# MoE tail reworked: token id and routing weight travel with each sorted row, expert outputs stay in SBUF, and results are scatter-added into the output

A Trainium2 kernel in raw Bass, reviewed for correctness before it was run.

## The reference

~~~python
import numpy as np
import jax
import jax.numpy as jnp
def _softmax(x, axis=-1):
    return jax.nn.softmax(x, axis=axis)
def _gelu(x):
    return jax.nn.gelu(x, approximate=True)
def _silu(x):
    return jax.nn.silu(x)
def _sigmoid(x):
    return jax.nn.sigmoid(x)
def _layernorm(x, axis=-1, eps=1e-05):
    m = jnp.mean(x, axis=axis, keepdims=True)
    v = jnp.var(x, axis=axis, keepdims=True)
    return (x - m) / jnp.sqrt(v + eps)
def _scatter_add(tgt, idx, src, axis=0):
    return tgt.at[idx].add(src)
def _segment_sum(src, seg, n):
    return jax.ops.segment_sum(src, seg, n)
kernel_name = 'mk_adj_ffn_d1_adj_r2_495cfe'
def setup_inputs(seed: int=0):
    np.random.seed(seed)
    _w = jnp.asarray
    def _rec_inputs():
        import jax
        import jax.numpy as jnp
        _gk = jax.random.key(seed)
        x = 4.136e-05 + 0.9999 * jax.random.normal(jax.random.fold_in(_gk, 1), (2048, 256), jnp.float32)
        _a = jax.random.bernoulli(jax.random.fold_in(_gk, 2), 0.00195312, (2048, 2048))
        _a = jnp.logical_or(_a, jnp.swapaxes(_a, -1, -2))
        _af = _a.astype(jnp.float32)
        adj = _af
        return (x, adj)
    x, adj = _rec_inputs()
    def _L0_gnn_setup():
        import jax, jax.numpy as jnp
        import numpy as np
        N = 8192
        D_IN = 256
        D_OUT = 256
        AVG_DEG = 32.0
        key = jax.random.key(seed)
        k1, k2, k3, k4 = jax.random.split(key, 4)
        p = AVG_DEG / N
        adjacency = (jax.random.uniform(k1, (N, N)) < p).astype(jnp.float32)
        adjacency = jnp.maximum(adjacency, adjacency.T)
        node_degree = jnp.sum(adjacency, axis=1, keepdims=True) + 1.0
        x = jax.random.normal(k2, (N, D_IN), dtype=jnp.float32)
        W = jax.random.normal(k3, (D_IN, D_OUT), dtype=jnp.float32) * (1.0 / np.sqrt(D_IN))
        b = jax.random.normal(k4, (D_OUT,), dtype=jnp.float32) * 0.01
        return {'x': x, 'adjacency': adjacency, 'node_degree': node_degree, 'W': W, 'b': b}
    _L0_gnn_all = _L0_gnn_setup()
    _L0_gnn_in = {k: v for k, v in _L0_gnn_all.items() if k in ('W', 'b')}
    del _L0_gnn_all
    def _L0_ffn_setup():
        import jax, jax.numpy as jnp
        import numpy as np
        E = 8
        K = 1
        D = 256
        I = 1024
        B, T = (2, 1024)
        key = jax.random.key(seed)
        ks = jax.random.split(key, 7)
        s = 0.02
        x = jax.random.normal(ks[0], (B, T, D), jnp.float32)
        gate_w = jax.random.normal(ks[1], (E, D), jnp.float32) * s
        w1 = jax.random.normal(ks[2], (E, I, D), jnp.float32) * s
        w2 = jax.random.normal(ks[3], (E, D, I), jnp.float32) * s
        w3 = jax.random.normal(ks[4], (E, I, D), jnp.float32) * s
        sw1 = jax.random.normal(ks[5], (I, D), jnp.float32) * s
        sw2 = jax.random.normal(ks[6], (D, I), jnp.float32) * s
        return {'x': x, 'gate_w': gate_w, 'w1': w1, 'w2': w2, 'w3': w3, 'sw1': sw1, 'sw2': sw2}
    _L0_ffn_all = _L0_ffn_setup()
    _L0_ffn_in = {k: v for k, v in _L0_ffn_all.items() if k in ('gate_w', 'w1', 'w2', 'w3', 'sw1', 'sw2')}
    del _L0_ffn_all
    return {'x': x, 'adj': adj, 'L0_gnn_W': _L0_gnn_in['W'], 'L0_gnn_b': _L0_gnn_in['b'], 'L0_ffn_gate_w': _L0_ffn_in['gate_w'], 'L0_ffn_w1': _L0_ffn_in['w1'], 'L0_ffn_w2': _L0_ffn_in['w2'], 'L0_ffn_w3': _L0_ffn_in['w3'], 'L0_ffn_sw1': _L0_ffn_in['sw1'], 'L0_ffn_sw2': _L0_ffn_in['sw2']}
def reference(x, adj, L0_gnn_W, L0_gnn_b, L0_ffn_gate_w, L0_ffn_w1, L0_ffn_w2, L0_ffn_w3, L0_ffn_sw1, L0_ffn_sw2):
    import jax
    import jax.numpy as jnp
    def _L0_gnn_ref(x, adjacency, node_degree, W, b):
        import jax, jax.numpy as jnp
        import numpy as np
        N = 8192
        D_IN = 256
        D_OUT = 256
        AVG_DEG = 32.0
        n = adjacency.shape[0]
        a_hat = adjacency + jnp.eye(n, dtype=adjacency.dtype)
        dinv = jax.lax.rsqrt(node_degree)
        a_norm = dinv * a_hat * dinv
        pooled = a_norm @ x + x
        return jax.nn.relu(pooled @ W + b)
    def _L0_ffn_ref(x, gate_w, w1, w2, w3, sw1, sw2):
        import jax, jax.numpy as jnp
        import numpy as np
        E = 8
        K = 1
        D = 256
        I = 1024
        B, T = (2, 1024)
        xf = x.reshape(-1, D)
        logits = xf @ gate_w.T
        wts, idx = jax.lax.top_k(logits, K)
        wts = jax.nn.softmax(wts, axis=-1)
        comb = jnp.einsum('nke,nk->ne', jax.nn.one_hot(idx, E, dtype=xf.dtype), wts)
        h = jax.nn.silu(jnp.einsum('nd,eid->nei', xf, w1)) * jnp.einsum('nd,eid->nei', xf, w3)
        y = jnp.einsum('nei,edi->nd', h * comb[:, :, None], w2)
        y = y + jax.nn.gelu(xf @ sw1.T, approximate=False) @ sw2.T
        return y.reshape(x.shape)
    deg = jnp.maximum((adj != 0).astype(jnp.float32).sum(-1), 1.0)
    x = x + _L0_gnn_ref(_layernorm(x, axis=-1), adj, deg[..., None], L0_gnn_W, L0_gnn_b)
    x = x + _L0_ffn_ref(_layernorm(x, axis=-1)[None], L0_ffn_gate_w, L0_ffn_w1, L0_ffn_w2, L0_ffn_w3, L0_ffn_sw1, L0_ffn_sw2)[0]
    return x
_drawn_inputs = setup_inputs
def setup_inputs(seed=0):
    import zlib
    import numpy as np
    out = dict(_drawn_inputs(seed))
    spreads = {}
    factors = {'L0_gnn_b': 8.0}
    for name, (base, spread) in spreads.items():
        noise = np.random.default_rng([zlib.crc32(name.encode()), seed]).standard_normal(out[name].shape)
        drawn = base * np.exp(spread * noise) if base else spread * noise
        out[name] = jnp.asarray(drawn.astype(out[name].dtype))
    for name, factor in factors.items():
        out[name] = (out[name] * factor).astype(out[name].dtype)
    return out
~~~

## The kernel before

This version passed the check below.

Parts that the change does not touch are left out, as marked.

~~~python
from contextlib import ExitStack
import concourse.bass as bass
from concourse import mybir
F32 = mybir.dt.float32
F32R = mybir.dt.float32r
BF16 = mybir.dt.bfloat16
I32 = mybir.dt.int32
U32 = mybir.dt.uint32
ALU = mybir.AluOpType
ACT = mybir.ActivationFunctionType
AX_X = mybir.AxisListType.X
P = 128
BANK = 512
EPS = 1e-5
def gnn_moe(nc, x_in, adj_t, w_in, b_in, gate_t, experts, sw1_t, sw2_t, out):
    N, D = x_in.shape
    E = gate_t.shape[1]
    I = sw1_t.shape[1]
    NT = N // P
    KD = D // P
    NI = I // P
    QT = BANK // P
    NQ = NT // QT
    CJ = 2
    NC = NT // CJ
    RAW = 4
    TURN = NT - 4
    AR = 4
    HALF = 2 * P
    NB = 2 * NQ * NI
    STEPS = NT + E - 1
    WCOL = experts.shape[2]
    W2AT = 2 * KD * I
    EC = 12
    ECW = WCOL // EC
    ER = 4
    EP = [0, W2AT // 4, W2AT, WCOL]
    EUP = W2AT // ECW
    IH = I // BANK
    assert KD == 2 and IH == 2 and NT == NQ * QT and RAW % 2 == 0 and NC % RAW == 0
    sorted_x = nc.dram_tensor("sorted_x", (STEPS * P, D), F32, kind="Internal").ap()
    sorted_y = nc.dram_tensor("sorted_y", (STEPS * P, D), F32, kind="Internal").ap()
    base = (nc.sbuf_base + 31) // 32 * 32
    top = [base]
    size = {F32: 4, F32R: 4, BF16: 2, I32: 4, U32: 4}
    def place(name, shape, dtype, at=None):
        n = size[dtype]
        for k in shape[1:]:
            n *= k
        n = (n + 31) // 32 * 32
        where = top if at is None else at
        t = nc.alloc_sbuf_tensor_at(name, shape, dtype, offset=where[0])
        where[0] += n
        assert where[0] <= nc.sbuf_usable_end, (name, where[0])
        return t
    resid = place("resid", [P, NT, D], F32)
    norm = place("norm", [P, NT, D], F32)
    xfT_hi = place("xfT_hi", [P, 2, KD, BANK], F32R)
    xfT_lo = place("xfT_lo", [P, 2, KD, BANK], F32R)
    gel = place("gel", [P, 2, HALF], F32)
    gel_hi = place("gel_hi", [P, 2, HALF], F32R)
    gel_lo = place("gel_lo", [P, 2, HALF], F32R)
    xs = place("xs", [P, 2, D], F32)
    xsT_hi = place("xsT_hi", [P, KD, P], F32R)
    xsT_lo = place("xsT_lo", [P, KD, P], F32R)
    ident = place("ident", [P, P], F32)
# ... lines 67 to 93 left out
    r_e = place("r_e", [P, E, NT], F32)
    r_s = place("r_s", [P, STEPS, E], F32)
    pos_f = place("pos_f", [P, NT], F32)
    pos = place("pos", [P, NT], U32)
    step_f = place("step_f", [P, STEPS], F32)
    step_chunks = place("step_chunks", [P, STEPS], I32)
    step_i = place("step_i", [P, STEPS], I32)
    step_slot = place("step_slot", [P, STEPS], I32)
    end_i = place("end_i", [P, E], I32)
    wt_d = place("wt_d", [P, NT], F32)
    wt_e = place("wt_e", [P, NT], F32)
    wt_r = place("wt_r", [P, NT], F32)
    wt = place("wt", [P, NT], F32)
    sw_at = [top[0]]
    sw1_hi = place("sw1_hi", [P, KD, I], F32R)
    sw1_lo = place("sw1_lo", [P, KD, I], F32R)
    sw2_r = place("sw2_r", [P, NI, 2, D], F32R)
    sil = place("sil", [P, I], F32, sw_at)
    hid = place("hid", [P, I], F32, sw_at)
    hidT_hi = place("hidT_hi", [P, NI, P], F32R, sw_at)
    hidT_lo = place("hidT_lo", [P, NI, P], F32R, sw_at)
    ysb = place("ysb", [P, 2, D], F32, sw_at)
    assert sw_at[0] <= top[0]
    zero_at = [top[0]]
    eraw = place("eraw", [P, ER, ECW], F32)
    zeros = place("zeros", [P, D], F32, zero_at)
    front = [top[0]]
    ering = place("ering", [P, 2, 2, WCOL], F32R)
    zz = place("zz", [P, NT, 2, D], F32R, front)
    araw = place("araw", [P, RAW, CJ, BANK], F32, front)
    a_hi = place("a_hi", [P, AR, BANK], F32R, front)
    a_lo = place("a_lo", [P, AR, BANK], F32R, front)
    sw1_raw = place("sw1_raw", [P, KD, I], F32, front)
    sw2_raw = place("sw2_raw", [P, NI, D], F32, front)
    w_raw = place("w_raw", [P, KD, D], F32, front)
    w_hi = place("w_hi", [P, KD, D], F32R, front)
# ... lines 130 to 132 left out
    xnT_hi = place("xnT_hi", [P, 2, KD, P], F32R, front)
    xnT_lo = place("xnT_lo", [P, 2, KD, P], F32R, front)
    agg = place("agg", [P, QT, D], F32, agg_at)
    count = place("count", [P, 2, CJ, BANK], BF16, front)
    assert front[0] <= top[0], (front[0], top[0])
    LAST = (NQ - 2) * 2 * NI
    STD_AT, XF_AT, GATE_AT, RANKS_AT = 6, 10, 12, 15
    with ExitStack() as ctx:
        bank = [ctx.enter_context(nc.psum_tensor(f"bank{i}", [P, BANK], F32)) for i in range(8)]
        def xf_bank(q, b):
            return bank[(0 if q == NQ - 1 else 4) + b]
        def logit_bank(q, b):
            return bank[(0 if q == NQ - 1 else 6) + b]
        def shared_bank(hq, k):
            return bank[(2 if hq > 2 * (NQ - 2) and hq % 2 else 6) + k]
        def sem(name):
            return ctx.enter_context(nc.semaphore(name))
# ... lines 150 to 203 left out
        elo_ok = sem("elo_ok")
        xs_loaded = [sem(f"xs_loaded{s}") for s in range(2)]
        xsT_ps = sem("xsT_ps")
        xsT_hi_ok = sem("xsT_hi_ok")
        xsT_lo_ok = sem("xsT_lo_ok")
        up_ps = sem("up_ps")
        silu_ok = sem("silu_ok")
        hid_ok = sem("hid_ok")
        hidT_ps = sem("hidT_ps")
        hidT_hi_ok = sem("hidT_hi_ok")
        hidT_lo_ok = sem("hidT_lo_ok")
        steps_done = sem("steps_done")
        y_copied = sem("y_copied")
        y_ok = sem("y_ok")
        y_stored = [sem(f"y_stored{s}") for s in range(2)]
        gathered = [sem(f"gathered{q}") for q in range(NQ)]
        out_ok = sem("out_ok")
        out_stored = sem("out_stored")
        def acc(it):
            return bank[it]
        def two_tiles(xfT, q, b):
            return xfT[:, q % 2, :, b * HALF:(b + 1) * HALF].rearrange("p k (t n) -> p t k n", t=2)
        block = ctx.enter_context(nc.Block())
        @block.sync
        def _(sp):
            for g in range(NQ):
                sp.dma_start(resid[:, g * QT:(g + 1) * QT, :],
                             x_in[g * QT * P:(g + 1) * QT * P, :].rearrange("(t p) d -> p t d", p=P)
                             ).then_inc(x_loaded[g], 16)
            def chunk(q, c, n):
                if n is not None:
                    sp.wait_ge(adj_lo_ok, (n - RAW + 1) * CJ)
                    sp.wait_ge(adj_counted, (n - RAW + 1) * CJ)
                src = adj_t[c * CJ * P:(c + 1) * CJ * P, bass.ds(q * BANK, BANK)]
                sp.dma_start(araw[:, c % RAW, :, :], src.rearrange("(j p) i -> p j i", p=P)
                             ).then_inc(adj_loaded[c % RAW], 16)
            for c in range(NC):
                chunk(0, c, c if c >= RAW else None)
            with sp.Fori(1, NQ) as q:
                for c in range(NC):
                    chunk(q, c, q * NC + c)
            sp.wait_ge(pad_zeroed, 16)
            for e in range(E):
                for c in range(EC):
                    n = e * EC + c
                    if n >= ER:
                        sp.wait_ge(elo_ok, n - ER + 1)
                    sp.dma_start(eraw[:, c % ER, :], experts[e, :, c * ECW:(c + 1) * ECW]
                                 ).then_inc(eraw_loaded[c % ER], 16)
            for q in range(NQ):
                sp.wait_ge(out_ok, QT * (q + 1))
                sp.dma_start(out[q * QT * P:(q + 1) * QT * P, :].rearrange("(t p) d -> p t d", p=P),
                             resid[:, q * QT:(q + 1) * QT, :]).then_inc(out_stored, 16)
            sp.wait_ge(out_stored, 16 * NQ)
        @block.gpsimd
        def _(pool):
            selfs = [0]
            def then_wait(ins):
                selfs[0] += 1
                ins.then_inc(pool_self, 1)
                pool.wait_ge(pool_self, selfs[0])
            then_wait(pool.memset(ident[:], 0.0))
            pool.affine_select(out=ident[:], in_=ident[:], compare_op=ALU.not_equal, fill=1.0, base=0,
                               pattern=[[-1, P]], channel_multiplier=1).then_inc(consts, 1)
            pool.memset(zeros[:], 0.0).then_inc(consts, 1)
            then_wait(pool.memset(ones[:], 1.0))
            pool.affine_select(out=before[:], in_=ones[:], compare_op=ALU.is_gt, fill=0.0, base=0,
                               pattern=[[1, P]], channel_multiplier=-1).then_inc(consts, 1)
            then_wait(pool.memset(upto[:], 1.0))
            pool.affine_select(out=upto[:], in_=upto[:], compare_op=ALU.is_ge, fill=0.0, base=0,
                               pattern=[[1, E], [-1, E]], channel_multiplier=0).then_inc(consts, 1)
            pool.iota(e_less[:], pattern=[[0, NT], [1, E]], base=-E, channel_multiplier=0,
                      allow_small_or_imprecise_dtypes=True).then_inc(consts, 1)
            pool.iota(k128[:], pattern=[[0, E], [P, NT]], base=0, channel_multiplier=0,
                      allow_small_or_imprecise_dtypes=True).then_inc(consts, 1)
            pool.iota(s_iota[:], pattern=[[1, STEPS], [0, E]], base=0, channel_multiplier=0,
                      allow_small_or_imprecise_dtypes=True).then_inc(consts, 1)
            def adj_lows(q, first, last):
                for j in range(first, last):
# ... lines 283 to 287 left out
            def first_lows():
                pool.wait_ge(bias_loaded, 16)
                for t in range(NT):
                    adj_low(t % (RAW * CJ), t)
                    pool.wait_ge(z_copied, t + 1)
                    pool.tensor_tensor(norm[:, t, :], norm[:, t, :], bias[:], ALU.add).then_inc(bias_added, 1)
            def shared_lows(first, n):
                with pool.Fori(0, n // 2) as m:
# ... lines 296 to 299 left out
            def expert_high(e, slot, h):
                src = experts[bass.ds(e, 1), :, :].rearrange("a p n -> (a p) n")
                pool.dma_start(ering[:, slot, 0, EP[h]:EP[h + 1]], src[:, EP[h]:EP[h + 1]]
                               ).then_inc(ehi_loaded[h], 16)
            def expert(e, slot, last=None):
                if last is not None:
                    pool.wait_ge(xsT_ps, last)
# ... lines 307 to 321 left out
            for q in range(1, NQ):
                adj_lows(q, AR, NT)
                shared_lows((q - 1) * 2 * NI, NI)
                if q < NQ - 1:
                    adj_lows(q + 1, 0, AR)
                    shared_lows((q - 1) * 2 * NI + NI, NI)
            pool.wait_ge(agg_free, NT)
            for h in range(3):
                expert_high(0, 0, h)
            shared_lows((2 * NQ - 3) * NI, NI)
            pool.wait_ge(pad_zeroed, 16)
            pool.wait_ge(routed, 2)
            for t in range(NT):
                pool.indirect_dma_start(out=sorted_x, out_offset=bass.IndirectOffsetOnAxis(ap=pos[:, t:t + 1], axis=0),
                                        in_=norm[:, t, :], in_offset=None).then_inc(scattered, 16)
            pool.wait_ge(elo_ok, EC)
            expert(1, 1)
            with pool.Fori(1, E // 2) as pair:
                for u in range(2):
                    last = pool.value_load(end_i[0:1, bass.ds(pair * 2 + (u - 2), 1)], min_val=1, max_val=STEPS + 1)
                    expert(pair * 2 + u, u, last)
            for s in range(2):
                pool.wait_ge(y_stored[s], 16 * ((STEPS + 1 - s) // 2))
            for t in range(NT):
                pool.indirect_dma_start(out=norm[:, t, :], out_offset=None, in_=sorted_y,
                                        in_offset=bass.IndirectOffsetOnAxis(ap=pos[:, t:t + 1], axis=0)
                                        ).then_inc(gathered[t // QT], 16)
        @block.scalar
        def _(act):
            act.dma_start(bias[:], b_in.rearrange("(a d) -> a d", a=1).partition_broadcast(P)
                          ).then_inc(bias_loaded, 16)
            act.dma_start(w_raw[:], w_in.rearrange("(k p) n -> p k n", p=P)).then_inc(w_loaded, 16)
            act.dma_start(gate_raw[:], gate_t.rearrange("(k p) n -> p k n", p=P)).then_inc(gate_loaded, 16)
# ... lines 355 to 359 left out
            def xn_high(t):
# ... lines 361 to 363 left out
                act.activation(xnT_hi[:, t % 2], bank[4 + t % 2][:, 0:D].rearrange("p (k n) -> p k n", k=KD),
                               ACT.Copy).then_inc(xnT_hi_ok, 1)
            def z_high(t):
                act.wait_ge(z_ps, t + 1)
                act.activation(zz[:, t, 0, :], bank[6 + t % 2][:, 0:D], ACT.Copy).then_inc(z_hi_ok, 1)
                act.activation(norm[:, t, :], bank[6 + t % 2][:, 0:D], ACT.Copy).then_inc(z_copied, 1)
            def adj_high(u, loads, used):
                act.wait_ge(adj_loaded[u // CJ], loads * 16)
                if used is not None:
                    act.wait_ge(agg_tile, used)
                act.activation(a_hi[:, u % AR, :], araw[:, u // CJ, u % CJ, :], ACT.Copy).then_inc(adj_hi_ok, 1)
            act.wait_ge(dve_consts, 1)
            stds(0)
            act.wait_ge(consts, 1)
            act.activation(ident_r[:], ident[:], ACT.Copy).then_inc(split_hi, 1)
            act.wait_ge(w_loaded, 16)
            act.activation(w_hi[:], w_raw[:], ACT.Copy).then_inc(split_hi, 1)
            xn_high(0)
            act.wait_ge(consts, 2)
            act.dma_start(sorted_x.rearrange("(s p) d -> p s d", p=P),
                          zeros[:, :].rearrange("p (a d) -> p a d", a=1).to_broadcast([P, STEPS, D])
                          ).then_inc(pad_zeroed, 16)
            for t in range(NT):
                if t + 1 < NT:
                    xn_high(t + 1)
                if t % QT == 2 and t // QT + 1 < NQ:
                    stds(t // QT + 1)
                adj_high(t % (RAW * CJ), t // (RAW * CJ) + 1, t - AR + 1 if t >= AR else None)
                z_high(t)
            def adj_highs(q, first, last):
# ... lines 394 to 396 left out
            def copy_sums(q):
                act.wait_ge(agg_sum, q + 1)
                for it in range(QT):
                    act.activation(agg[:, it, :], acc(it)[:, 0:D], ACT.Copy).then_inc(agg_copied, 1)
            def xfT_highs(q):
                for b in range(2):
                    act.wait_ge(xfT_ps, 2 * q + b + 1)
                    act.activation(two_tiles(xfT_hi, q, b),
                                   xf_bank(q, b)[:, :].rearrange("p (t k n) -> p t k n", t=2, k=KD),
                                   ACT.Copy).then_inc(xfT_hi_ok, 1)
            def shared_blocks(first, n):
                def one(u, m, early):
                    act.wait_ge(sh_ps, m + 1)
# ... lines 410 to 413 left out
                    if not early:
                        act.wait_ge(sh_used, m - 1)
                    act.activation(gel_hi[:, u, :], gel[:, u, :], ACT.Copy).then_inc(sh_hi, 1)
                skip = 2 if first == 0 else 0
                for m in range(skip):
# ... lines 419 to 422 left out
            def split_shared():
                act.wait_ge(gate_loaded, 16)
                act.wait_ge(dve_consts, 2)
                act.activation(gate_r[:, :, 0:E], gate_raw[:], ACT.Copy).then_inc(split_hi, 1)
                act.wait_ge(shared_loaded, 32)
                act.activation(sw1_hi[:], sw1_raw[:], ACT.Copy).then_inc(split_hi, 1)
                act.activation(sw2_r[:, :, 0, :], sw2_raw[:], ACT.Copy).then_inc(split_hi, 1)
            adj_highs(1, 0, AR)
            copy_sums(0)
            for q in range(1, NQ):
# ... lines 433 to 440 left out
                if q < NQ - 1:
                    shared_blocks((q - 1) * 2 * NI, NI)
                    adj_highs(q + 1, 0, AR)
                    shared_blocks((q - 1) * 2 * NI + NI, NI)
            shared_blocks(LAST, STD_AT)
            stds(2 * NQ - 1)
            shared_blocks(LAST + STD_AT, XF_AT - STD_AT)
            xfT_highs(NQ - 1)
            shared_blocks(LAST + XF_AT, 4 * NI - XF_AT)
            act.wait_ge(top1_ok, 1)
            act.activation(wt_e[:], wt_d[:], ACT.Exp).then_inc(exp_ok, 1)
            def load_rows(s, u, dep):
                if dep is not None:
                    act.wait_ge(xsT_ps, dep)
                act.dma_start(xs[:, u, :], sorted_x[bass.ds(s * P, P), :]).then_inc(xs_loaded[u], 16)
            def rows_high(n):
                act.wait_ge(xsT_ps, n)
                act.activation(xsT_hi[:], bank[7][:, 0:D].rearrange("p (k n) -> p k n", k=KD), ACT.Copy
                               ).then_inc(xsT_hi_ok, 1)
            def silus(s):
                for h in range(IH):
                    act.wait_ge(up_ps, s * IH + (h + 1))
                    act.activation(sil[:, h * BANK:(h + 1) * BANK], bank[h][:, :], ACT.Silu).then_inc(silu_ok, 1)
            def y_copy(s, u, reuse):
                act.wait_ge(steps_done, s + 2)
                if reuse is not None:
                    act.wait_ge(y_stored[u], reuse * 16)
                act.activation(ysb[:, u, :], bank[6][:, 0:D], ACT.Copy).then_inc(y_copied, 1)
            def hid_highs(s):
                for h in range(IH):
                    act.wait_ge(hidT_ps, s * IH + (h + 1))
                    act.activation(hidT_hi[:, h * 4:(h + 1) * 4, :],
                                   bank[4 + h][:, :].rearrange("p (k n) -> p k n", n=P), ACT.Copy
                                   ).then_inc(hidT_hi_ok, 1)
            def y_store(s, u):
                act.wait_ge(y_ok, s + 1)
                act.dma_start(sorted_y[bass.ds(s * P, P), :], ysb[:, u, :]).then_inc(y_stored[u], 16)
            def step(s, u, i):
                if not isinstance(s, int) or s + 2 < STEPS:
                    load_rows(s + 2, 1 - u, s + 1)
                silus(s)
                if not isinstance(s, int) or s + 1 < STEPS:
                    rows_high(s + 2)
                y_copy(s - 1, u, None if isinstance(i, int) and i == 0 else i)
                hid_highs(s)
                y_store(s - 1, u)
            act.wait_ge(scattered, 16 * NT)
            load_rows(0, 0, None)
            load_rows(1, 1, None)
            rows_high(1)
            load_rows(2, 0, 1)
            silus(0)
            rows_high(2)
            hid_highs(0)
            for u in range(2):
                step(1 + u, u, 0)
            with act.Fori(1, (STEPS - 3) // 2) as i:
                for u in range(2):
                    step(i * 2 + (1 + u), u, i)
            for u in range(2):
                step(STEPS - 2 + u, u, (STEPS - 3) // 2)
            y_copy(STEPS - 1, 0, (STEPS - 1) // 2)
            y_store(STEPS - 1, 0)
        @block.vector
        def _(dve):
            selfs = [0]
            def chained(ins):
                selfs[0] += 1
                ins.then_inc(dve_self, 1)
# ... lines 510 to 524 left out
            def normalize(k, tiles_of):
# ... lines 526 to 528 left out
                for i, t in enumerate(tiles_of):
                    dve.tensor_scalar(norm[:, t, :], resid[:, t, :], mv[:, i, 0:1], rstd[:, i:i + 1],
                                      ALU.subtract, ALU.mult).then_inc(ln_ready, 1)
            def group(q):
                return range(q * QT, (q + 1) * QT)
            def xn_low(t):
# ... lines 535 to 542 left out
            def count_chunk(q, r, loads, n, first):
                dve.wait_ge(adj_loaded[r], loads * 16)
                into = count[:, q % 2, :, :]
                if first:
                    dve.tensor_scalar(into, araw[:, r, :, :], 0.0, None, ALU.not_equal).then_inc(adj_counted, CJ)
                else:
                    dve.wait_ge(adj_counted, n * CJ)
# ... lines 550 to 588 left out
            def inverse_degree(q):
                dve.wait_ge(deg_ps, q + 1)
                chained(dve.tensor_scalar(deg[:], bank[5][:, 0:QT], 1.0, None, ALU.max))
                settle()
                dve.reciprocal(dinv2[:], deg[:]).then_inc(dinv_ok, 1)
            def finish_gnn(q):
                for it in range(QT):
# ... lines 596 to 616 left out
            def logits(q):
# ... lines 618 to 623 left out
                for b in range(2):
                    at = logit[:, q * QT + 2 * b:q * QT + 2 * b + 2, :]
                    dve.tensor_tensor(at, part(b, 0), at, ALU.add).then_inc(logit_ok, 1)
            def add_shared(hq):
                dve.wait_ge(sh_used, (hq + 1) * NI)
                for k in range(2):
                    chained(dve.tensor_tensor(resid[:, hq * 2 + k, :], shared_bank(hq, k)[:, 0:D],
                                              resid[:, hq * 2 + k, :], ALU.add))
                settle()
                for k in range(2):
                    dve.tensor_tensor(resid[:, hq * 2 + k, :], shared_bank(hq, k)[:, D:2 * D],
                                      resid[:, hq * 2 + k, :], ALU.add).then_inc(sh_free, 1)
            inverse_degree(0)
            finish_gnn(0)
# ... lines 638 to 653 left out
            dve.wait_ge(ln_ready, NT + (NQ - 1) * QT)
            variances(group(NQ - 1))
            normalize(2 * NQ - 1, group(NQ - 1))
            xfT_lows(NQ - 1)
            add_shared(2 * (NQ - 2))
            logits(NQ - 1)
            dve.wait_ge(logit_ok, 2 * NQ)
            dve.wait_ge(consts, 7)
            def step(ins):
                chained(ins)
                settle()
            def over_e(ap):
                return ap.rearrange("p (t a) -> p t a", a=1).to_broadcast([P, NT, E])
            step(dve.tensor_reduce(top1[:], logit[:], AX_X, ALU.max))
            step(dve.tensor_tensor(hot[:], logit[:], over_e(top1[:]), ALU.is_equal))
            step(dve.tensor_tensor(r_a[:], hot[:], e_less[:], ALU.mult))
            step(dve.tensor_reduce(choice[:], r_a[:], AX_X, ALU.min))
            step(dve.tensor_tensor(hot[:], e_less[:], over_e(choice[:]), ALU.is_equal))
            dve.tensor_copy(hot_b[:], hot[:]).then_inc(hot_ok, 1)
            dve.tensor_tensor(wt_d[:], top1[:], top1[:], ALU.subtract).then_inc(top1_ok, 1)
            dve.wait_ge(rank_ps, 1)
            ZT = NT // 2
# ... lines 676 to 693 left out
            step(dve.tensor_scalar(ebase[:], ebase[:], float(P), None, ALU.mult))
            step(dve.tensor_tensor(r_a[:], r_a[:],
                                   ebase[:].rearrange("p (a e) -> p a e", a=1).to_broadcast([P, NT, E]), ALU.add))
            step(dve.tensor_tensor(r_a[:], r_a[:], hot[:], ALU.mult))
            step(dve.tensor_reduce(pos_f[:], r_a[:], AX_X, ALU.add))
            dve.tensor_copy(pos[:], pos_f[:]).then_inc(routed, 1)
            step(dve.tensor_tensor(r_s[:], ends[:].rearrange("p (a e) -> p a e", a=1).to_broadcast([P, STEPS, E]),
                                   s_iota[:], ALU.is_le))
            step(dve.tensor_reduce(step_f[:], r_s[:], AX_X, ALU.add))
            step(dve.tensor_scalar(step_i[:], step_f[:], float(E - 1), None, ALU.min))
            step(dve.tensor_scalar(step_slot[:], step_i[:], 1, None, ALU.bitwise_and))
            step(dve.tensor_scalar(step_f[:], step_f[:], float(E - 1), float(EC), ALU.min, ALU.mult))
            step(dve.tensor_scalar(step_chunks[:], step_f[:], float(EUP), None, ALU.add))
            dve.tensor_scalar(end_i[:], ends[:], 1.0, None, ALU.add).then_inc(routed, 1)
            add_shared(2 * NQ - 3)
            for m in range(NB - 2 * NI, NB):
                if m == NB - NI + 2:
                    add_shared(2 * NQ - 2)
                dve.wait_ge(sh_hi, m + 1)
                dve.tensor_tensor(gel_lo[:, m % 2, :], gel[:, m % 2, :], gel_hi[:, m % 2, :].bitcast(F32),
                                  ALU.subtract).then_inc(sh_lo, 1)
                c = m - (NB - 2 * NI)
                if c < EC:
                    if c * ECW in EP:
                        dve.wait_ge(ehi_loaded[EP.index(c * ECW)], 16)
                    dve.wait_ge(eraw_loaded[c % ER], (c // ER + 1) * 16)
                    dve.tensor_tensor(ering[:, 0, 1, c * ECW:(c + 1) * ECW], eraw[:, c % ER, :],
                                      ering[:, 0, 0, c * ECW:(c + 1) * ECW].bitcast(F32),
                                      ALU.subtract).then_inc(elo_ok, 1)
            add_shared(2 * NQ - 1)
            dve.wait_ge(exp_ok, 1)
            step(dve.reciprocal(wt_r[:], wt_e[:]))
            dve.tensor_tensor(wt[:], wt_e[:], wt_r[:], ALU.mult).then_inc(wt_ok, 1)
            def rows_low(n):
                dve.wait_ge(xsT_hi_ok, n)
                dve.tensor_tensor(xsT_lo[:], bank[7][:, 0:D].rearrange("p (k n) -> p k n", k=KD),
                                  xsT_hi[:].bitcast(F32), ALU.subtract).then_inc(xsT_lo_ok, 1)
            def hids(s):
                for h in range(IH):
                    dve.wait_ge(silu_ok, s * IH + (h + 1))
                    dve.tensor_tensor(hid[:, h * BANK:(h + 1) * BANK], bank[2 + h][:, :],
                                      sil[:, h * BANK:(h + 1) * BANK], ALU.mult).then_inc(hid_ok, 1)
            def hid_lows(s):
                for h in range(IH):
                    dve.wait_ge(hidT_hi_ok, s * IH + (h + 1))
                    dve.tensor_tensor(hidT_lo[:, h * 4:(h + 1) * 4, :],
                                      bank[4 + h][:, :].rearrange("p (k n) -> p k n", n=P),
                                      hidT_hi[:, h * 4:(h + 1) * 4, :].bitcast(F32), ALU.subtract
                                      ).then_inc(hidT_lo_ok, 1)
            def y_add(s, u):
                dve.wait_ge(y_copied, s + 1)
                dve.tensor_tensor(ysb[:, u, :], bank[6][:, D:2 * D], ysb[:, u, :], ALU.add).then_inc(y_ok, 1)
            rows_low(1)
            hids(0)
            rows_low(2)
            hid_lows(0)
            def one_step(s, u, more):
                hids(s)
                if more:
                    rows_low(s + 2)
                y_add(s - 1, u)
                hid_lows(s)
            with dve.Fori(0, (STEPS - 3) // 2) as i:
                for u in range(2):
                    one_step(i * 2 + (1 + u), u, True)
            for u in range(2):
                one_step(STEPS - 2 + u, u, u == 0)
            y_add(STEPS - 1, (STEPS - 1) % 2)
            dve.wait_ge(wt_ok, 1)
            for q in range(NQ):
                dve.wait_ge(gathered[q], 16 * QT)
                for t in group(q):
                    dve.scalar_tensor_tensor(resid[:, t, :], norm[:, t, :], wt[:, t:t + 1], resid[:, t, :],
                                             ALU.mult, ALU.add).then_inc(out_ok, 1)
        @block.tensor
        def _(pe):
            def transposes(into, source):
                for k in range(KD):
                    ins = pe.transpose(into[:, k * P:(k + 1) * P], source[:, k * P:(k + 1) * P], ident[:])
                return ins
            def xn_transpose(t):
                pe.wait_ge(ln_ready, t + 1)
                if t >= 2:
                    pe.wait_ge(xnT_lo_ok, t - 1)
                transposes(bank[4 + t % 2], norm[:, t, :]).then_inc(xnT_ps, 1)
            def z_tile(t):
                pe.wait_ge(xnT_lo_ok, t + 1)
# ... lines 781 to 789 left out
                ins.then_inc(z_ps, 1)
            def agg_part(j, s, n, first=False):
                pe.wait_ge(adj_lo_ok, n + 1)
                zt = zz[:, bass.ds(j, 1), :, :].rearrange("p a h d -> p (a h d)")
                for it in range(QT):
# ... lines 795 to 798 left out
                    ins = pe.matmul(acc(it)[:, 0:D], a_lo[:, s, it * P:(it + 1) * P], zt[:, 0:D],
                                    start=False, stop=False)
                ins.then_inc(agg_tile, 1)
            def agg_end(q):
                for it in range(QT):
                    ins = pe.matmul(acc(it)[:, :], ident_r[:], zz[:, q * QT + it, :, :].rearrange("p h d -> p (h d)"),
                                    start=False, stop=True)
                ins.then_inc(agg_sum, 1)
                pe.wait_ge(adj_counted, (q + 1) * NT)
                for it in range(QT):
                    for j in range(CJ):
                        ins = pe.matmul(bank[5][:, it:it + 1], count[:, q % 2, j, it * P:(it + 1) * P],
                                        ones[:, 0:1], start=j == 0, stop=j == CJ - 1)
                ins.then_inc(deg_ps, 1)
            pe.wait_ge(consts, 3)
            pe.wait_ge(split_lo, 1)
            xn_transpose(0)
            for t in range(NT):
                if t + 1 < NT:
                    xn_transpose(t + 1)
                z_tile(t)
# ... lines 820 to 838 left out
            def xf_transposes(q):
                if q == NQ - 1:
                    pe.wait_ge(agg_free, NT)
                elif q > 0:
                    pe.wait_ge(sh_gelu, 2 * q * NI)
                for it in range(QT):
                    t = q * QT + it
# ... lines 846 to 849 left out
            def gate(q):
                if 0 < q < NQ - 1:
                    pe.wait_ge(sh_free, 2 * q * 2)
                for it in range(QT):
                    pe.wait_ge(xfT_lo_ok, 2 * q + (2 if q == NQ - 1 else it // 2 + 1))
                    n = 0
                    for k in range(KD):
# ... lines 857 to 875 left out
            def shared_down(m):
# ... lines 877 to 879 left out
                if ib == 0 and hq:
                    if hq <= 2 * (NQ - 2):
                        pe.wait_ge(sh_free, hq * 2)
                    elif hq == 2 * NQ - 3:
                        pe.wait_ge(agg_free, NT)
                    else:
                        pe.wait_ge(sh_free, (hq - 1) * 2)
                pe.wait_ge(sh_lo, m + 1)
                for k in range(2):
# ... lines 889 to 901 left out
            def ranks():
                pe.wait_ge(hot_ok, 1)
                flat = hot_b[:].rearrange("p t e -> p (t e)")
                pe.matmul(bank[0][:, 0:NT * E], ones[:], flat, start=True, stop=True)
                pe.matmul(bank[1][:, 0:NT * E], before[:], flat, start=True, stop=True).then_inc(rank_ps, 1)
            for q in range(1, NQ):
                agg_quarter(q)
# ... lines 909 to 915 left out
            def rows_transpose(u, loads):
                pe.wait_ge(xs_loaded[u], loads * 16)
                transposes(bank[7], xs[:, u, :]).then_inc(xsT_ps, 1)
            def up(s):
                chunks = pe.value_load(step_chunks[0:1, bass.ds(s, 1)], min_val=EUP, max_val=E * EC)
# ... lines 921 to 923 left out
                for h in range(IH):
                    if not isinstance(s, int) or s > 0:
                        pe.wait_ge(hid_ok, s * IH + (h - 1))
                    for w in range(2):
                        n = 0
# ... lines 929 to 937 left out
            def hid_transposes(s):
                for h in range(IH):
                    pe.wait_ge(hid_ok, s * IH + (h + 1))
                    for k in range(NI // IH):
                        ins = pe.transpose(bank[4 + h][:, k * P:(k + 1) * P],
                                           hid[:, h * BANK + k * P:h * BANK + (k + 1) * P], ident[:])
                    ins.then_inc(hidT_ps, 1)
            def down(s):
# ... lines 946 to 948 left out
                if not isinstance(s, int) or s > 0:
                    pe.wait_ge(y_ok, s)
                for k in range(NI):
                    if k % (NI // IH) == 0:
                        pe.wait_ge(hidT_lo_ok, s * IH + (k // (NI // IH) + 1))
                    w2 = ering[:, bass.ds(slot, 1), :, W2AT + k * D:W2AT + (k + 1) * D].rearrange("p a h n -> p (a h) n")
                    pe.matmul(bank[6][:, :], hidT_hi[:, k, :], w2, start=k == 0, stop=False)
# ... lines 956 to 959 left out
                ins.then_inc(steps_done, 1)
            pe.wait_ge(sh_free, 2 * 2 * NQ)
            pe.transpose(bank[7][:, 0:P], ident[:], ident[:]).then_inc(steps_done, 1)
            rows_transpose(0, 1)
            up(0)
            rows_transpose(1, 1)
            hid_transposes(0)
            def one_step(s, u, loads):
                up(s)
                if loads is not None:
# ... lines 970 to 982 left out
def kernel(x, adj, L0_gnn_W, L0_gnn_b, L0_ffn_gate_w, L0_ffn_w1, L0_ffn_w2, L0_ffn_w3, L0_ffn_sw1, L0_ffn_sw2):
# ... lines 984 to 1004 left out
    args = [nc.dram_tensor(k, v.shape, mybir.dt.from_np(v.dtype), kind="ExternalInput").ap()
            for k, v in arrays.items()]
    out = nc.dram_tensor("out", np.asarray(x).shape, F32, kind="ExternalOutput").ap()
# ... lines 1008 to 1011 left out
~~~

## The change

The change removes the `sorted_y` round trip through DRAM and the final gather and combine. Each row scattered into `sorted_x` now carries two extra columns, its token number and its top-1 weight. The weight is folded into the hidden activation, and each step's output stays in `y_rows`. The residual plus the shared FFN is written to `out` early, and each finished step is then added into `out` by an accumulating indirect DMA, with padding rows dropped by the bounds check. The softmax exponential moves earlier so that the weight is ready before the scatter.

~~~diff
--- before.py
+++ after.py
@@ -37,10 +37,10 @@
     EP = [0, W2AT // 4, W2AT, WCOL]
     EUP = W2AT // ECW
     IH = I // BANK
     assert KD == 2 and IH == 2 and NT == NQ * QT and RAW % 2 == 0 and NC % RAW == 0
-    sorted_x = nc.dram_tensor("sorted_x", (STEPS * P, D), F32, kind="Internal").ap()
-    sorted_y = nc.dram_tensor("sorted_y", (STEPS * P, D), F32, kind="Internal").ap()
+    ROW = D + 2
+    sorted_x = nc.dram_tensor("sorted_x", (STEPS * P, ROW), F32, kind="Internal").ap()
     base = (nc.sbuf_base + 31) // 32 * 32
     top = [base]
     size = {F32: 4, F32R: 4, BF16: 2, I32: 4, U32: 4}
     def place(name, shape, dtype, at=None):
@@ -53,11 +53,15 @@
         where[0] += n
         assert where[0] <= nc.sbuf_usable_end, (name, where[0])
         return t
     resid = place("resid", [P, NT, D], F32)
-    norm = place("norm", [P, NT, D], F32)
+    y_at = [top[0]]
+    rows = place("rows", [P, NT, ROW], F32)
+    norm = rows[:, :, 0:D]
     xfT_hi = place("xfT_hi", [P, 2, KD, BANK], F32R)
     xfT_lo = place("xfT_lo", [P, 2, KD, BANK], F32R)
+    y_rows = place("y_rows", [P, STEPS, D], F32, y_at)
+    assert y_at[0] <= top[0]
     gel = place("gel", [P, 2, HALF], F32)
     gel_hi = place("gel_hi", [P, 2, HALF], F32R)
     gel_lo = place("gel_lo", [P, 2, HALF], F32R)
     xs = place("xs", [P, 2, D], F32)
@@ -102,22 +106,22 @@
     end_i = place("end_i", [P, E], I32)
     wt_d = place("wt_d", [P, NT], F32)
     wt_e = place("wt_e", [P, NT], F32)
     wt_r = place("wt_r", [P, NT], F32)
-    wt = place("wt", [P, NT], F32)
+    meta = place("meta", [P, STEPS, 2], F32)
+    row_token = place("row_token", [P, STEPS], U32)
     sw_at = [top[0]]
     sw1_hi = place("sw1_hi", [P, KD, I], F32R)
     sw1_lo = place("sw1_lo", [P, KD, I], F32R)
     sw2_r = place("sw2_r", [P, NI, 2, D], F32R)
     sil = place("sil", [P, I], F32, sw_at)
     hid = place("hid", [P, I], F32, sw_at)
     hidT_hi = place("hidT_hi", [P, NI, P], F32R, sw_at)
     hidT_lo = place("hidT_lo", [P, NI, P], F32R, sw_at)
-    ysb = place("ysb", [P, 2, D], F32, sw_at)
     assert sw_at[0] <= top[0]
     zero_at = [top[0]]
     eraw = place("eraw", [P, ER, ECW], F32)
-    zeros = place("zeros", [P, D], F32, zero_at)
+    zeros = place("zeros", [P, ROW], F32, zero_at)
     front = [top[0]]
     ering = place("ering", [P, 2, 2, WCOL], F32R)
     zz = place("zz", [P, NT, 2, D], F32R, front)
     araw = place("araw", [P, RAW, CJ, BANK], F32, front)
@@ -135,9 +139,9 @@
     agg = place("agg", [P, QT, D], F32, agg_at)
     count = place("count", [P, 2, CJ, BANK], BF16, front)
     assert front[0] <= top[0], (front[0], top[0])
     LAST = (NQ - 2) * 2 * NI
-    STD_AT, XF_AT, GATE_AT, RANKS_AT = 6, 10, 12, 15
+    STD_AT, XF_AT, GATE_AT, RANKS_AT, EXP_AT = 6, 10, 12, 15, 18
     with ExitStack() as ctx:
         bank = [ctx.enter_context(nc.psum_tensor(f"bank{i}", [P, BANK], F32)) for i in range(8)]
         def xf_bank(q, b):
             return bank[(0 if q == NQ - 1 else 4) + b]
@@ -214,11 +218,11 @@
         hidT_lo_ok = sem("hidT_lo_ok")
         steps_done = sem("steps_done")
         y_copied = sem("y_copied")
         y_ok = sem("y_ok")
-        y_stored = [sem(f"y_stored{s}") for s in range(2)]
-        gathered = [sem(f"gathered{q}") for q in range(NQ)]
-        out_ok = sem("out_ok")
+        meta_loaded = sem("meta_loaded")
+        token_ok = sem("token_ok")
+        x2_stored = sem("x2_stored")
         out_stored = sem("out_stored")
         def acc(it):
             return bank[it]
         def two_tiles(xfT, q, b):
@@ -249,13 +253,8 @@
                     if n >= ER:
                         sp.wait_ge(elo_ok, n - ER + 1)
                     sp.dma_start(eraw[:, c % ER, :], experts[e, :, c * ECW:(c + 1) * ECW]
                                  ).then_inc(eraw_loaded[c % ER], 16)
-            for q in range(NQ):
-                sp.wait_ge(out_ok, QT * (q + 1))
-                sp.dma_start(out[q * QT * P:(q + 1) * QT * P, :].rearrange("(t p) d -> p t d", p=P),
-                             resid[:, q * QT:(q + 1) * QT, :]).then_inc(out_stored, 16)
-            sp.wait_ge(out_stored, 16 * NQ)
         @block.gpsimd
         def _(pool):
             selfs = [0]
             def then_wait(ins):
@@ -264,9 +263,12 @@
                 pool.wait_ge(pool_self, selfs[0])
             then_wait(pool.memset(ident[:], 0.0))
             pool.affine_select(out=ident[:], in_=ident[:], compare_op=ALU.not_equal, fill=1.0, base=0,
                                pattern=[[-1, P]], channel_multiplier=1).then_inc(consts, 1)
-            pool.memset(zeros[:], 0.0).then_inc(consts, 1)
+            pool.memset(zeros[:, 0:D], 0.0).then_inc(consts, 1)
+            pool.memset(zeros[:, D:ROW], float(2 * NT * P)).then_inc(consts, 1)
+            pool.iota(rows[:, :, D:D + 1], pattern=[[P, NT], [0, 1]], base=0, channel_multiplier=1,
+                      allow_small_or_imprecise_dtypes=True).then_inc(consts, 1)
             then_wait(pool.memset(ones[:], 1.0))
             pool.affine_select(out=before[:], in_=ones[:], compare_op=ALU.is_gt, fill=0.0, base=0,
                                pattern=[[1, P]], channel_multiplier=-1).then_inc(consts, 1)
             then_wait(pool.memset(upto[:], 1.0))
@@ -330,23 +332,26 @@
                 expert_high(0, 0, h)
             shared_lows((2 * NQ - 3) * NI, NI)
             pool.wait_ge(pad_zeroed, 16)
             pool.wait_ge(routed, 2)
+            pool.wait_ge(wt_ok, 1)
             for t in range(NT):
                 pool.indirect_dma_start(out=sorted_x, out_offset=bass.IndirectOffsetOnAxis(ap=pos[:, t:t + 1], axis=0),
-                                        in_=norm[:, t, :], in_offset=None).then_inc(scattered, 16)
+                                        in_=rows[:, t, :], in_offset=None).then_inc(scattered, 16)
             pool.wait_ge(elo_ok, EC)
             expert(1, 1)
             with pool.Fori(1, E // 2) as pair:
                 for u in range(2):
                     last = pool.value_load(end_i[0:1, bass.ds(pair * 2 + (u - 2), 1)], min_val=1, max_val=STEPS + 1)
                     expert(pair * 2 + u, u, last)
-            for s in range(2):
-                pool.wait_ge(y_stored[s], 16 * ((STEPS + 1 - s) // 2))
-            for t in range(NT):
-                pool.indirect_dma_start(out=norm[:, t, :], out_offset=None, in_=sorted_y,
-                                        in_offset=bass.IndirectOffsetOnAxis(ap=pos[:, t:t + 1], axis=0)
-                                        ).then_inc(gathered[t // QT], 16)
+            pool.wait_ge(x2_stored, 16)
+            pool.wait_ge(token_ok, 1)
+            for s in range(STEPS):
+                pool.wait_ge(y_ok, s + 1)
+                pool.indirect_dma_start(out=out, out_offset=bass.IndirectOffsetOnAxis(ap=row_token[:, s:s + 1], axis=0),
+                                        in_=y_rows[:, s, :], in_offset=None, bounds_check=NT * P - 1,
+                                        oob_is_err=False, compute_op=ALU.add).then_inc(out_stored, 16)
+            pool.wait_ge(out_stored, 16 * STEPS)
         @block.scalar
         def _(act):
             act.dma_start(bias[:], b_in.rearrange("(a d) -> a d", a=1).partition_broadcast(P)
                           ).then_inc(bias_loaded, 16)
@@ -378,11 +383,11 @@
             act.activation(ident_r[:], ident[:], ACT.Copy).then_inc(split_hi, 1)
             act.wait_ge(w_loaded, 16)
             act.activation(w_hi[:], w_raw[:], ACT.Copy).then_inc(split_hi, 1)
             xn_high(0)
-            act.wait_ge(consts, 2)
+            act.wait_ge(consts, 3)
             act.dma_start(sorted_x.rearrange("(s p) d -> p s d", p=P),
-                          zeros[:, :].rearrange("p (a d) -> p a d", a=1).to_broadcast([P, STEPS, D])
+                          zeros[:, :].rearrange("p (a d) -> p a d", a=1).to_broadcast([P, STEPS, ROW])
                           ).then_inc(pad_zeroed, 16)
             for t in range(NT):
                 if t + 1 < NT:
                     xn_high(t + 1)
@@ -445,63 +450,60 @@
             shared_blocks(LAST, STD_AT)
             stds(2 * NQ - 1)
             shared_blocks(LAST + STD_AT, XF_AT - STD_AT)
             xfT_highs(NQ - 1)
-            shared_blocks(LAST + XF_AT, 4 * NI - XF_AT)
+            shared_blocks(LAST + XF_AT, EXP_AT - XF_AT)
             act.wait_ge(top1_ok, 1)
             act.activation(wt_e[:], wt_d[:], ACT.Exp).then_inc(exp_ok, 1)
+            shared_blocks(LAST + EXP_AT, 4 * NI - EXP_AT)
             def load_rows(s, u, dep):
                 if dep is not None:
                     act.wait_ge(xsT_ps, dep)
-                act.dma_start(xs[:, u, :], sorted_x[bass.ds(s * P, P), :]).then_inc(xs_loaded[u], 16)
+                act.dma_start(xs[:, u, :], sorted_x[bass.ds(s * P, P), 0:D]).then_inc(xs_loaded[u], 16)
             def rows_high(n):
                 act.wait_ge(xsT_ps, n)
                 act.activation(xsT_hi[:], bank[7][:, 0:D].rearrange("p (k n) -> p k n", k=KD), ACT.Copy
                                ).then_inc(xsT_hi_ok, 1)
             def silus(s):
                 for h in range(IH):
                     act.wait_ge(up_ps, s * IH + (h + 1))
                     act.activation(sil[:, h * BANK:(h + 1) * BANK], bank[h][:, :], ACT.Silu).then_inc(silu_ok, 1)
-            def y_copy(s, u, reuse):
+            def y_copy(s):
                 act.wait_ge(steps_done, s + 2)
-                if reuse is not None:
-                    act.wait_ge(y_stored[u], reuse * 16)
-                act.activation(ysb[:, u, :], bank[6][:, 0:D], ACT.Copy).then_inc(y_copied, 1)
+                act.activation(y_rows[:, bass.ds(s, 1), :].rearrange("p a d -> p (a d)"), bank[6][:, 0:D],
+                               ACT.Copy).then_inc(y_copied, 1)
             def hid_highs(s):
                 for h in range(IH):
                     act.wait_ge(hidT_ps, s * IH + (h + 1))
                     act.activation(hidT_hi[:, h * 4:(h + 1) * 4, :],
                                    bank[4 + h][:, :].rearrange("p (k n) -> p k n", n=P), ACT.Copy
                                    ).then_inc(hidT_hi_ok, 1)
-            def y_store(s, u):
-                act.wait_ge(y_ok, s + 1)
-                act.dma_start(sorted_y[bass.ds(s * P, P), :], ysb[:, u, :]).then_inc(y_stored[u], 16)
-            def step(s, u, i):
+            def step(s, u):
                 if not isinstance(s, int) or s + 2 < STEPS:
                     load_rows(s + 2, 1 - u, s + 1)
                 silus(s)
                 if not isinstance(s, int) or s + 1 < STEPS:
                     rows_high(s + 2)
-                y_copy(s - 1, u, None if isinstance(i, int) and i == 0 else i)
+                y_copy(s - 1)
                 hid_highs(s)
-                y_store(s - 1, u)
             act.wait_ge(scattered, 16 * NT)
             load_rows(0, 0, None)
             load_rows(1, 1, None)
+            act.dma_start(meta[:], sorted_x.rearrange("(s p) d -> p s d", p=P)[:, :, D:ROW]
+                          ).then_inc(meta_loaded, 16)
             rows_high(1)
             load_rows(2, 0, 1)
             silus(0)
             rows_high(2)
+            act.wait_ge(sh_free, 2 * 2 * NQ)
+            act.dma_start(out.rearrange("(t p) d -> p t d", p=P), resid[:]).then_inc(x2_stored, 16)
             hid_highs(0)
+            with act.Fori(0, (STEPS - 3) // 2) as i:
+                for u in range(2):
+                    step(i * 2 + (1 + u), u)
             for u in range(2):
-                step(1 + u, u, 0)
-            with act.Fori(1, (STEPS - 3) // 2) as i:
-                for u in range(2):
-                    step(i * 2 + (1 + u), u, i)
-            for u in range(2):
-                step(STEPS - 2 + u, u, (STEPS - 3) // 2)
-            y_copy(STEPS - 1, 0, (STEPS - 1) // 2)
-            y_store(STEPS - 1, 0)
+                step(STEPS - 2 + u, u)
+            y_copy(STEPS - 1)
         @block.vector
         def _(dve):
             selfs = [0]
             def chained(ins):
@@ -657,9 +659,9 @@
             xfT_lows(NQ - 1)
             add_shared(2 * (NQ - 2))
             logits(NQ - 1)
             dve.wait_ge(logit_ok, 2 * NQ)
-            dve.wait_ge(consts, 7)
+            dve.wait_ge(consts, 9)
             def step(ins):
                 chained(ins)
                 settle()
             def over_e(ap):
@@ -704,8 +706,11 @@
             step(dve.tensor_scalar(step_slot[:], step_i[:], 1, None, ALU.bitwise_and))
             step(dve.tensor_scalar(step_f[:], step_f[:], float(E - 1), float(EC), ALU.min, ALU.mult))
             step(dve.tensor_scalar(step_chunks[:], step_f[:], float(EUP), None, ALU.add))
             dve.tensor_scalar(end_i[:], ends[:], 1.0, None, ALU.add).then_inc(routed, 1)
+            dve.wait_ge(exp_ok, 1)
+            step(dve.reciprocal(wt_r[:], wt_e[:]))
+            dve.tensor_tensor(rows[:, :, D + 1], wt_e[:], wt_r[:], ALU.mult).then_inc(wt_ok, 1)
             add_shared(2 * NQ - 3)
             for m in range(NB - 2 * NI, NB):
                 if m == NB - NI + 2:
                     add_shared(2 * NQ - 2)
@@ -720,52 +725,48 @@
                     dve.tensor_tensor(ering[:, 0, 1, c * ECW:(c + 1) * ECW], eraw[:, c % ER, :],
                                       ering[:, 0, 0, c * ECW:(c + 1) * ECW].bitcast(F32),
                                       ALU.subtract).then_inc(elo_ok, 1)
             add_shared(2 * NQ - 1)
-            dve.wait_ge(exp_ok, 1)
-            step(dve.reciprocal(wt_r[:], wt_e[:]))
-            dve.tensor_tensor(wt[:], wt_e[:], wt_r[:], ALU.mult).then_inc(wt_ok, 1)
             def rows_low(n):
                 dve.wait_ge(xsT_hi_ok, n)
                 dve.tensor_tensor(xsT_lo[:], bank[7][:, 0:D].rearrange("p (k n) -> p k n", k=KD),
                                   xsT_hi[:].bitcast(F32), ALU.subtract).then_inc(xsT_lo_ok, 1)
             def hids(s):
                 for h in range(IH):
                     dve.wait_ge(silu_ok, s * IH + (h + 1))
-                    dve.tensor_tensor(hid[:, h * BANK:(h + 1) * BANK], bank[2 + h][:, :],
-                                      sil[:, h * BANK:(h + 1) * BANK], ALU.mult).then_inc(hid_ok, 1)
+                    dve.scalar_tensor_tensor(hid[:, h * BANK:(h + 1) * BANK], bank[2 + h][:, :],
+                                             meta[:, bass.ds(s, 1), 1:2].rearrange("p a b -> p (a b)"),
+                                             sil[:, h * BANK:(h + 1) * BANK], ALU.mult, ALU.mult
+                                             ).then_inc(hid_ok, 1)
             def hid_lows(s):
                 for h in range(IH):
                     dve.wait_ge(hidT_hi_ok, s * IH + (h + 1))
                     dve.tensor_tensor(hidT_lo[:, h * 4:(h + 1) * 4, :],
                                       bank[4 + h][:, :].rearrange("p (k n) -> p k n", n=P),
                                       hidT_hi[:, h * 4:(h + 1) * 4, :].bitcast(F32), ALU.subtract
                                       ).then_inc(hidT_lo_ok, 1)
-            def y_add(s, u):
+            def y_add(s):
                 dve.wait_ge(y_copied, s + 1)
-                dve.tensor_tensor(ysb[:, u, :], bank[6][:, D:2 * D], ysb[:, u, :], ALU.add).then_inc(y_ok, 1)
+                y = y_rows[:, bass.ds(s, 1), :].rearrange("p a d -> p (a d)")
+                dve.tensor_tensor(y, bank[6][:, D:2 * D], y, ALU.add).then_inc(y_ok, 1)
             rows_low(1)
+            dve.wait_ge(meta_loaded, 16)
+            dve.tensor_copy(row_token[:], meta[:, :, 0]).then_inc(token_ok, 1)
             hids(0)
             rows_low(2)
             hid_lows(0)
-            def one_step(s, u, more):
+            def one_step(s, more):
                 hids(s)
                 if more:
                     rows_low(s + 2)
-                y_add(s - 1, u)
+                y_add(s - 1)
                 hid_lows(s)
             with dve.Fori(0, (STEPS - 3) // 2) as i:
                 for u in range(2):
-                    one_step(i * 2 + (1 + u), u, True)
+                    one_step(i * 2 + (1 + u), True)
             for u in range(2):
-                one_step(STEPS - 2 + u, u, u == 0)
-            y_add(STEPS - 1, (STEPS - 1) % 2)
-            dve.wait_ge(wt_ok, 1)
-            for q in range(NQ):
-                dve.wait_ge(gathered[q], 16 * QT)
-                for t in group(q):
-                    dve.scalar_tensor_tensor(resid[:, t, :], norm[:, t, :], wt[:, t:t + 1], resid[:, t, :],
-                                             ALU.mult, ALU.add).then_inc(out_ok, 1)
+                one_step(STEPS - 2 + u, u == 0)
+            y_add(STEPS - 1)
         @block.tensor
         def _(pe):
             def transposes(into, source):
                 for k in range(KD):
@@ -809,9 +810,9 @@
                     for j in range(CJ):
                         ins = pe.matmul(bank[5][:, it:it + 1], count[:, q % 2, j, it * P:(it + 1) * P],
                                         ones[:, 0:1], start=j == 0, stop=j == CJ - 1)
                 ins.then_inc(deg_ps, 1)
-            pe.wait_ge(consts, 3)
+            pe.wait_ge(consts, 5)
             pe.wait_ge(split_lo, 1)
             xn_transpose(0)
             for t in range(NT):
                 if t + 1 < NT:
~~~

## The check

The check is the build for the chip, then a run in the instruction-level simulator with its race detector on. The run must end, and the outputs must be finite and agree with the reference within bounds. The ways it can end:

A. it passes
B. a data race: two accesses to the same memory (SBUF, PSUM or DRAM) that nothing orders, a PSUM bank conflict among them
C. a semaphore race: a wait that different increments can meet, or an increment or clear that is not ordered with a wait and can change what the wait sees
D. deadlock or hang: instructions wait on each other for ever, whether the build finds the cycle, the simulator stops, or the run times out
E. NaN or inf turns up in an output or on the way
F. wrong values: finite, but they differ from the reference by more than the check allows
G. a read of memory that was never written or still holds another tile's data, or an access out of bounds
H. the build refuses the kernel: no space, an operand or instruction that the hardware rules do not allow, or a check of the builder such as low-precision accumulation
I. the chip stops the program with an error

## The review, before the run

Sizes: NT=16, STEPS=23, D=256, ROW=258, NI=8, NB=64, LAST=32.

**Aliasing of `y_rows`.** It takes 23·1024 = 23552 bytes from the start of `rows` (16512 bytes) and runs 7040 bytes into `xfT_hi`, inside the 32896 bytes available. The scatter DMAs read `rows`, and ACT holds `act.wait_ge(scattered, 16 * NT)` before any `y_copy`. PE's last reads of `xfT_hi` precede the first `steps_done`, which itself follows `pe.wait_ge(sh_free, 2 * 2 * NQ)`. No step slot is reused, so dropping `y_stored` is sound. ACT, DVE and the pool DMA are chained by `y_copied` and `y_ok`. `bank[6]` keeps `pe.wait_ge(y_ok, s)`.

**`consts` counts.** The order is now ident 1, zeros 2, pad tail 3, token iota 4, before 5, upto 6, e_less 7, k128 8, s_iota 9. The waits 3 (ACT pad DMA), 5 (PE) and 9 (DVE) match. The iota reaches pool's own scatter through DVE's wait for 9 and then `wt_ok`.

**Strided columns of `rows`.** The iota writes column D while DVE may be writing `norm` in columns 0..255. The bytes are disjoint. The old kernel already interleaved engines this way in `two_tiles`.

**Earlier Exp, deadlock.** DVE now waits on `exp_ok` before it supplies `sh_lo` for blocks 48..63. ACT runs Exp after block 49. That block's visible wait is `sh_used` ≥ 48, which is down(47), and its low half comes from pool's `shared_lows(40, 8)`. ACT also needs up(49) issued before down(48). The hidden PE loop must run one block ahead, which the two-slot `gel` and the `m - 1` wait suggest. Block 50 would need down(48), so 18 is the last workable point. `top1_ok` is raised before DVE waits on `rank_ps`. The ACT segments are 8 and 14 blocks, both even.

**Loop trips.** ACT and DVE run s=1..20 in the loop, then 21 and 22. `y_copy` covers s=0..22, and pool waits `y_ok` up to 23. `out_stored` is awaited only at its total of 16·23.

**Output.** `act.wait_ge(sh_free, 2 * 2 * NQ)` is 16, all eight `add_shared` calls, before `resid` is stored. Pool waits `x2_stored` before the first add. Token t·128+p matches `"(t p) d -> p t d"`.

**Padding.** Padding rows hold zeros in x, token 4096 and weight 4096. Their hidden value is 0·4096·0 = 0. Index 4096 exceeds `bounds_check=NT * P - 1`, with `oob_is_err=False`.

**Overlapping accumulates.** Nothing orders one step's add against the next. The Trainium skill, "DMA: Bandwidth & Descriptors", says that an accumulate loses data beside another access to the same bytes, and that indices must be unique within one DMA. Each token sits in exactly one sorted position, so the in-bounds rows are disjoint within and across steps. The old unordered scatters into `sorted_x` relied on the same disjointness and passed. A detector that charged an indirect add with all of `out`, or did not drop the rows numbered 4096, would complain.

**Dynamic operands.** `meta[:, bass.ds(s, 1), 1:2].rearrange("p a b -> p (a b)")` is a [P,1] pointer scalar at a register-held offset, and it merges two size-1 dims. Register offsets on PE operands were already used; one on a pointer scalar is new in the code shown. `scalar_tensor_tensor` has a single PSUM tensor input, which is legal.

**Initialised reads and space.** `sorted_x` is filled at the new width before the scatter, so `meta` is defined. `zeros` still sits under `eraw`, guarded by `pad_zeroed`. Net SBUF growth is about 352 bytes against an estimated few KiB of slack.

**Numerics.** The top-1 weight is exp(0)·1 = 1, so moving it changes nothing material.

The least trusted place is the 23 accumulating indirect DMAs in flight on `out`. The register-offset pointer scalar is next.

A 0.68, B 0.11, C 0.01, D 0.05, E 0.01, F 0.03, G 0.03, H 0.07, I 0.01

Forecast: A

## The result

The version passed the check.

## Why

The version passed. The earlier kernel also passed, so only the changed orderings need an account. Every "slip" below is not run.

**Exp against the shared blocks.** On DVE, `dve.wait_ge(exp_ok, 1)` now stands before the loop over `m` that raises `sh_lo` for blocks 48 to 63. On ACT, `shared_blocks(LAST + XF_AT, EXP_AT - XF_AT)` covers blocks 42 to 49, and the Exp follows. In block 49, `act.wait_ge(sh_used, m - 1)` asks for 48, which the blocks up to 47 supply. Their low halves come from the pool engine (`shared_lows((2 * NQ - 3) * NI, NI)` gives 40 to 47), so nothing that DVE does after its wait on `exp_ok` is needed.

Slip: with `EXP_AT` = 20, block 50 on ACT would stand before the Exp and wait for `sh_used` 49. PE's down for block 48 would wait on `pe.wait_ge(sh_lo, m + 1)`, and DVE, which raises that value, would still stand at `exp_ok`. The three would wait on each other.

**`y_rows` over `rows` and `xfT_hi`.** `y_rows` is 23552 bytes against 16512 for `rows`, so it reaches 7040 bytes into `xfT_hi`. The scatter's reads of `rows` end before `act.wait_ge(scattered, 16 * NT)`. The first `y_copy` also waits for `steps_done` 2, and PE raises the first of these only after `pe.wait_ge(sh_free, 2 * 2 * NQ)`. By then all shared blocks have read `xfT_hi`. Each step has its own slot, so removing `y_stored` removes nothing that was needed.

**`out`.** `resid` is stored after `act.wait_ge(sh_free, 2 * 2 * NQ)`, which is 16: eight `add_shared` calls of two increments each. The pool engine waits `pool.wait_ge(x2_stored, 16)` before the first add, and `pool.wait_ge(y_ok, s + 1)` before each one. Without the first wait, the store could overwrite sums already added. The 23 adds do not wait for each other. They stay correct because a token has one sorted position, so no two adds name the same row of `out`.

**Padding.** Every row of `sorted_x` is first filled with zeros in the data columns and 4096 in the last two. A padding row then gives 0 · 4096 · 0 = 0, and its index 4096 lies past `bounds_check=NT * P - 1`. A pad index inside 0..2047 would have made many rows of one DMA share a destination.

**`consts`.** Two new increments shift the later ones by two, and the waits moved to 3, 5 and 9. At the old value 2, the pad DMA would not be ordered after the memset of `zeros[:, D:ROW]`.

**Values.** `meta`, `y_rows` and `row_token` share the order "(s p)", so weight, output and destination belong to the same row. The reference also multiplies `h` by `comb` before `w2`. All token numbers are small integers, exact in fp32.

The evidence does not settle how the race detector treats unordered accumulating DMAs into one tensor: by the rows they name, or by some allowance. PE's shared-block loop is left out, so its running one block ahead follows only from the pass.

## On a chip

The overlapping adds keep within the rule of the Trainium skill, "DMA: Bandwidth & Descriptors", since every row of `out` is named once. No chip run is shown, so it stays open whether the chip drops the repeated pad index 4096 as the simulator did, and how much time the 1032-byte rows of `sorted_x` and the 8-byte runs of the `meta` load cost.

## The review in hindsight

The forecast was right. The step that decided it was the count around the moved Exp: it took block 49's wait as 48, traced the low halves of blocks 40 to 47 to the pool engine rather than to DVE, and found that 18 is the last workable value of `EXP_AT`. It also separated the overlapping adds by their rows instead of demanding an order between them, and said what a coarser detector would do.

One supporting argument is weak. For the strided columns of `rows` it wrote "The old kernel already interleaved engines this way in `two_tiles`". In the printed code, only ACT writes `two_tiles(xfT_hi, q, b)`. That shows strided halves of one tensor, not two engines writing interleaved columns of it. The conclusion did not need the precedent: column `D` and columns 0 to 255 share no bytes, and DVE's `dve.wait_ge(consts, 9)` before `wt_ok` orders the iota before the scatter.

The space estimate of 352 bytes is correct as a sum. The "few KiB of slack" beside it could only be an estimate.

## What to carry to other kernels

When a computation moves earlier on one engine, find the last item it now follows and the first item its consumer now holds back, and count whether the former needs the latter. When a counting semaphore gains increments, recount every wait on it. Accumulating DMAs may overlap only where they touch different bytes, and a plain store to the same bytes must be waited for first, as the Trainium skill's DMA page says.
